# A change to a kernel

A Trainium2 kernel in raw Bass. Each change is traced through the code before it is run; then its result is given, and at the end why.

## The inputs

From the reference program:

~~~python
kernel_name = 'mk_dlrm_tower_d1_rec_r8_011a5e'
~~~

The reference program's inputs, by name, type and shape:

~~~text
r_dense_output: float32 [2048, 128]
ids: int32 [2048, 26]
tbl_0: float32 [1000, 128]
tbl_1: float32 [1250, 128]
tbl_2: float32 [12500, 128]
tbl_3: float32 [1250, 128]
tbl_4: float32 [125000, 128]
tbl_5: float32 [1250, 128]
tbl_6: float32 [12500, 128]
tbl_7: float32 [1000, 128]
tbl_8: float32 [1000, 128]
tbl_9: float32 [1250, 128]
tbl_10: float32 [1000, 128]
tbl_11: float32 [12500, 128]
tbl_12: float32 [1250, 128]
tbl_13: float32 [12500, 128]
tbl_14: float32 [1000, 128]
tbl_15: float32 [1250, 128]
tbl_16: float32 [12500, 128]
tbl_17: float32 [1000, 128]
tbl_18: float32 [1000, 128]
tbl_19: float32 [1000, 128]
tbl_20: float32 [12500, 128]
tbl_21: float32 [1250, 128]
tbl_22: float32 [1000, 128]
tbl_23: float32 [1000, 128]
tbl_24: float32 [1250, 128]
tbl_25: float32 [1000, 128]
W_top1: float32 [607, 512]
b_top1: float32 [512]
W_top2: float32 [512, 256]
b_top2: float32 [256]
W_top3: float32 [256, 1]
~~~

## The kernel

This version passes the check below.

~~~python
from contextlib import ExitStack
import concourse.bass as bass
from concourse import mybir
F32 = mybir.dt.float32
F32R = mybir.dt.float32r
U32 = mybir.dt.uint32
F16 = mybir.dt.float16
I32 = mybir.dt.int32
ALU = mybir.AluOpType
ACT = mybir.ActivationFunctionType
P = 128
D = 128
TABLE_ROWS = [1000, 1250, 12500, 1250, 125000, 1250, 12500, 1000, 1000, 1250, 1000, 12500, 1250,
              12500, 1000, 1250, 12500, 1000, 1000, 1000, 12500, 1250, 1000, 1000, 1250, 1000]
SELECTED = [0, 7, 8, 10, 14, 17, 18]
FETCHED = [f for f in range(len(TABLE_ROWS)) if f not in SELECTED]
SLOTS = [0] + [1 + f for f in SELECTED] + [1 + f for f in FETCHED]
F = len(SLOTS)
K_MAX = (F - 1) // 2
PAIRS = F * (F - 1) // 2
ZC = 3
ZK = PAIRS // ZC
SUB = 32
QUADS = P // SUB
GM = P - SUB + F
ROWS = 1000
CHUNKS = 8
CR = ROWS // CHUNKS
PARTS = 2
LEADING = 0xFFFFF000
STAGES = 4
RING = 3
NS = len(SELECTED)
NF = len(FETCHED)
S0 = 1 + NS
GROUP_SIZES = [4, 4, 4, 4, 2, 1]
GROUPS = [(S0 + sum(GROUP_SIZES[:g]), S0 + sum(GROUP_SIZES[:g + 1])) for g in range(len(GROUP_SIZES))]
NG = len(GROUPS)
assert GROUPS[-1][1] == F
GRAMS = 4
GB = SUB // GRAMS
TURNS = NG + 1
SKIPPED = 2
BANKS = 2
def group_turn(i, u, g):
    if isinstance(i, int) and i == 0:
        return SKIPPED + u * NG + g
    return i * (2 * TURNS) + (u * TURNS + (g + 1 if g else 0))
def pairs_turn(i, u, last=False):
    return i * (2 * TURNS) + (2 * TURNS + u if last else (u + 2) * TURNS + 1)
def turn_bank(u, g, first):
    return group_turn(0, u, g) % BANKS if first else (u * TURNS + (g + 1 if g else 0)) % BANKS
def pairs_bank(u, last):
    return pairs_turn(0, u, last) % BANKS
def pair_rows():
    first = {}
    n = D
    for a in range(F):
        for b in range(a + 1, F):
            first[a, b] = n
            n += 1
    rows = []
    for k in range(1, K_MAX + 1):
        for f in range(F):
            a, b = SLOTS[f], SLOTS[(f + k) % F]
            rows.append(first[min(a, b), max(a, b)])
    return rows
def tower(nc, dense_t, ids_fetched, ids_selected, tables, w1_pairs, w1_dense, w2, w3, b1, b2, out):
    B = dense_t.shape[1]
    H1 = w1_dense.shape[2]
    H2 = w2.shape[1]
    C1 = H1 // P
    N = 2 * P
    NP = B // N
    ROW = CHUNKS * D
    assert (C1, GRAMS, NG, NS) == (4, 4, 6, 7)
    with ExitStack() as ctx:
        def sb(name, shape, dt):
            return ctx.enter_context(nc.sbuf_tensor(name, shape, dt))
        def psum(name, shape):
            return ctx.enter_context(nc.psum_tensor(name, shape, F32))
        def sem(name):
            return ctx.enter_context(nc.semaphore(name))
        ident = sb("ident", [P, P], F32)
        row_i = sb("row_i", [CR, 1], I32)
        row_id = sb("row_id", [CR, 1], F32)
        w1z = sb("w1z", [ZK, ZC, H1], F32)
        w1ab = sb("w1ab", [P, 2, H1], F32)
        w1d = sb("w1d", [P, H1], F32)
        w2s = sb("w2s", [P, C1, H2], F32)
        b1s = sb("b1s", [P, C1], F32)
        w3s = sb("w3s", [P, H2], F32)
        b2s = sb("b2s", [P, H2], F32)
        parts = sb("parts", [CR, NS, PARTS, ROW], F32R)
        idx = sb("idx", [P, 2, NF], I32)
        rows = sb("rows", [P, 2, NF, D], F32)
        ids_b = sb("ids_b", [CR, NS, N], I32)
        ids_s = sb("ids_s", [CR, NS, N], F16)
        onehot = sb("onehot", [CR, RING, CHUNKS, N], F32R)
        staged = sb("staged", [P, S0, N], F32)
        feat = sb("feat", [P, 2, P, SUB], F32)
        gram = sb("gram", [P, 2, F, SUB], F32)
        z = sb("z", [P, 2, F + K_MAX, SUB], F32)
        pairs = sb("pairs", [P, 2, K_MAX, F], F32)
        zt = sb("zt", [P, ZC + 1, N], F32)
        h1 = sb("h1", [P, C1, N], F32)
        h2 = sb("h2", [P, 2, H2], F32)
        h2w = sb("h2w", [P, 2, H2], F32)
        y = sb("y", [P, B // P], F32)
        yt = sb("yt", [B // P, P], F32)
        staging = feat[0:CR, 1, :, :].rearrange("p s f -> p (s f)")
        tables_s = [staging[:, k * ROW:(k + 1) * ROW] for k in range(STAGES)]
        leading = [z[0:CR, :, :, :].rearrange("p u g f -> p (u g f)")[:, k * ROW:(k + 1) * ROW]
                   for k in range(2)]
        turn_ps = psum("turn_ps", [P, 2, 512])
        gram_ps = psum("gram_ps", [P, 2, GB * P])
        pick_ps = psum("pick_ps", [P, 512])[:, 0:N]
        mlp_ps = psum("mlp_ps", [P, 512])[:, 0:N]
        ids_in = [sem(f"ids_in{u}") for u in range(2)]
        rows_in = [[sem(f"rows_in{u}_{g}") for g in range(NG)] for u in range(2)]
        ids_b_in = sem("ids_b_in")
        staged_in = sem("staged_in")
        zt_in = sem("zt_in")
        table_in = [sem(f"table_in{o}") for o in range(NS)]
        w1z_in = sem("w1z_in")
        w1ab_in = sem("w1ab_in")
        mlp_in = sem("mlp_in")
        y_out = sem("y_out")
        pool_passed = sem("pool_passed")
        sp_passed = sem("sp_passed")
        ident_zero = sem("ident_zero")
        ident_done = sem("ident_done")
        row_i_done = sem("row_i_done")
        row_id_done = sem("row_id_done")
        feat_zero = sem("feat_zero")
        w1d_done = sem("w1d_done")
        leading_done = sem("leading_done")
        high_done = sem("high_done")
        low_done = sem("low_done")
        turned = sem("turned")
        turn_taken = sem("turn_taken")
        staged_taken = sem("staged_taken")
        ids_s_done = sem("ids_s_done")
        onehot_done = sem("onehot_done")
        picked = sem("picked")
        pick_taken = sem("pick_taken")
        grammed = sem("grammed")
        gram_taken = sem("gram_taken")
        z_done = sem("z_done")
        pairs_done = sem("pairs_done")
        hidden = sem("hidden")
        hidden_taken = sem("hidden_taken")
        second = sem("second")
        second_taken = sem("second_taken")
        scored = sem("scored")
        y_turned = sem("y_turned")
        yt_done = sem("yt_done")
        rows_free = TURNS * 2
        def columns(half):
            return slice(0, N) if half is None else slice(half * P, (half + 1) * P)
        block = ctx.enter_context(nc.Block())
        @block.sync
        def _(sp):
            def load_ids(i, u):
                sp.dma_start(idx[:, u, :], ids_fetched[bass.ds(i * N + u * P, P), :])\
                    .then_inc(ids_in[u], 16)
            def load_ids_b(i):
                sp.dma_start(ids_b[:, :, :], ids_selected[:, bass.ds(i * N, N)]
                             .rearrange("(a t) n -> a t n", a=1).to_broadcast([CR, NS, N]))\
                    .then_inc(ids_b_in, 16)
            def load_dense(i):
                sp.dma_start(staged[:, 0, :], dense_t[:, bass.ds(i * N, N)]).then_inc(staged_in, 16)
            def load_zt(i):
                sp.dma_start(zt[:, ZC, :], dense_t[:, bass.ds(i * N, N)]).then_inc(zt_in, 16)
            load_ids(0, 0)
            load_ids_b(0)
            def load_table(o):
                sp.dma_start(tables_s[o % STAGES], tables[SELECTED[o]].rearrange("(r c) d -> r (c d)", c=CHUNKS))\
                    .then_inc(table_in[o], 16)
            for o in range(STAGES):
                load_table(o)
                if o == 0:
                    load_ids(0, 1)
            load_dense(0)
            load_zt(0)
            for o in range(STAGES, NS):
                sp.wait_ge(low_done, o - STAGES + 1)
                load_table(o)
            sp.wait_ge(ids_s_done, 1)
            load_ids_b(1)
            sp.wait_ge(rows_in[0][NG // 2], 16 * (GROUPS[NG // 2][1] - GROUPS[NG // 2][0]))
            sp.dma_start(w1ab[:, :, :], w1_dense.rearrange("a k n -> k a n")).then_inc(w1ab_in, 16)
            sp.dma_start(w1z[:, :, :], w1_pairs.rearrange("(c k) n -> k c n", c=ZC)).then_inc(w1z_in, 16)
            sp.dma_start(w2s[:, :, :], w2.rearrange("(c k) n -> k c n", c=C1)).then_inc(mlp_in, 16)
            sp.dma_start(w3s[:, :], w3.to_broadcast([P, H2])).then_inc(mlp_in, 16)
            sp.dma_start(b1s[:, :], b1).then_inc(mlp_in, 16)
            sp.dma_start(b2s[:, :], b2.to_broadcast([P, H2])).then_inc(mlp_in, 16)
            last_group = 16 * (GROUPS[-1][1] - GROUPS[-1][0])
            def next_ids(i, u):
                sp.wait_ge(rows_in[u][NG - 1], i * last_group + last_group)
                sp.sem_inc(sp_passed, 1)
                load_ids(i + 1, u)
            def next_dense(i):
                sp.wait_ge(staged_taken, i * 2 + 2)
                sp.sem_inc(sp_passed, 1)
                load_dense(i + 1)
            def next_ids_b(i):
                sp.wait_ge(ids_s_done, i + 2)
                sp.sem_inc(sp_passed, 1)
                load_ids_b(i + 2)
            def pair(i):
                next_ids(i, 0)
                next_dense(i)
                next_ids(i, 1)
                sp.wait_ge(hidden, i * C1)
                sp.sem_inc(sp_passed, 1)
                load_zt(i)
            next_ids(0, 0)
            next_dense(0)
            next_ids(0, 1)
            next_ids_b(0)
            with sp.Fori(1, NP - 2) as i:
                pair(i)
                next_ids_b(i)
            pair(NP - 2)
            sp.wait_ge(hidden, (NP - 1) * C1)
            load_zt(NP - 1)
            sp.wait_ge(yt_done, 1)
            sp.dma_start(out.rearrange("(t p) a -> t (p a)", p=P), yt[:, :]).then_inc(y_out, 16)
            sp.wait_ge(y_out, 16)
        @block.gpsimd
        def _(pool):
            pool.memset(ident[:, :], 0.0).then_inc(ident_zero, 1)
            pool.wait_ge(ident_zero, 1)
            pool.affine_select(out=ident[:, :], in_=ident[:, :], compare_op=ALU.not_equal, fill=1.0,
                               base=0, pattern=[[-1, P]], channel_multiplier=1).then_inc(ident_done, 1)
            pool.iota(row_i[:, :], pattern=[[0, 1]], base=0, channel_multiplier=CHUNKS)\
                .then_inc(row_i_done, 1)
            with pool.Fori(0, NP) as i:
                for u in range(2):
                    pool.wait_ge(ids_in[u], i * 16 + 16)
                    pool.sem_inc(pool_passed, 1)
                    for g, (a, b) in enumerate(GROUPS):
                        pool.wait_ge(turned, i * (2 * TURNS) + (u * TURNS + g + SKIPPED + 1))
                        pool.sem_inc(pool_passed, 1)
                        for s in range(a, b):
                            n = s - S0
                            pool.indirect_dma_start(
                                rows[:, u, n, :], None, tables[FETCHED[n]],
                                bass.IndirectOffsetOnAxis(ap=idx[:, u, n:n + 1], axis=0))\
                                .then_inc(rows_in[u][g], 16)
        @block.tensor
        def _(pe):
            def turn_rows(i, u, g, first=False):
                a, b = GROUPS[g]
                bank = turn_bank(u, g, first)
                pe.wait_ge(rows_in[u][g], i * (16 * (b - a)) + 16 * (b - a))
                pe.wait_ge(turn_taken, group_turn(i, u, g) + 1)
                for s in range(a, b):
                    t = pe.transpose(turn_ps[:, bank, (s - a) * P:(s - a + 1) * P],
                                     rows[:, u, s - S0, :], ident[:, :])
                t.then_inc(turned, 1)
            def gram_blocks(i, u, c):
                if c == 0:
                    pe.wait_ge(turn_taken, group_turn(i, u, NG - 1) + (BANKS + 1))
                    pe.wait_ge(staged_taken, i * 2 + (u + 1))
                pe.wait_ge(gram_taken, i * (2 * GRAMS) + (u * GRAMS + c + 1))
                for k in range(GB):
                    j = c * GB + k
                    m = pe.matmul(gram_ps[0:GM, c % 2, k * P:k * P + QUADS * F]
                                  .rearrange("p (s g) -> p s g", s=QUADS),
                                  feat[:, u, j * QUADS:(j + 1) * QUADS, :].rearrange("d s f -> d (s f)")[:, 0:GM],
                                  feat[:, u, j * QUADS:(j + 1) * QUADS, 0:F],
                                  start=True, stop=True)
                m.then_inc(grammed, 1)
            def turn_pairs(i, u, last=False):
                pe.wait_ge(pairs_done, i * 2 + (u + 1))
                pe.wait_ge(turn_taken, pairs_turn(i, u, last) + 1)
                flat = pairs[:, u, :, :].rearrange("p k f -> p (k f)")
                for c in range(ZC):
                    t = pe.transpose(turn_ps[0:ZK, pairs_bank(u, last), c * P:(c + 1) * P],
                                     flat[:, c * ZK:(c + 1) * ZK], ident[:, :])
                t.then_inc(turned, 1)
            def pick(i, o):
                pe.wait_ge(onehot_done, i * NS + (o + 1))
                pe.wait_ge(pick_taken, i * NS + (o + 1))
                for c in range(CHUNKS):
                    for q in range(PARTS):
                        m = pe.matmul(pick_ps, parts[:, o, q, c * D:(c + 1) * D],
                                      onehot[:, o % RING, c, :], start=(c == 0 and q == 0),
                                      stop=(c == CHUNKS - 1 and q == PARTS - 1))
                m.then_inc(picked, 1)
            def layer1(i, n, ps=mlp_ps, half=None, last=False):
                x = columns(half)
                if n == 0:
                    pe.wait_ge(turn_taken, pairs_turn(i, 0 if half == 0 else 1, last) + (BANKS + 1))
                    pe.wait_ge(zt_in, i * 16 + 16)
                for c in range(ZC):
                    pe.matmul(ps[:, x], w1z[:, c, n * P:(n + 1) * P], zt[0:ZK, c, x],
                              start=(c == 0), stop=False)
                pe.matmul(ps[:, x], w1d[:, n * P:(n + 1) * P], zt[:, ZC, x],
                          start=False, stop=True).then_inc(hidden, 1)
            def layer1_in_turn(i, n):
                if n == 0:
                    pe.wait_ge(second_taken, i * 2 + 1)
                else:
                    pe.wait_ge(hidden_taken, i * C1 + n)
                layer1(i, n)
            def layer2(i, u, ps=mlp_ps):
                for c in range(C1):
                    m = pe.matmul(ps, h1[:, c, u * P:(u + 1) * P], w2s[:, c, :],
                                  start=(c == 0), stop=(c == C1 - 1))
                m.then_inc(second, 1)
            def layer2_in_turn(i, u):
                if u == 0:
                    pe.wait_ge(hidden_taken, i * C1 + C1)
                else:
                    pe.wait_ge(second_taken, i * 2 + 2)
                layer2(i, u)
            pe.sem_inc(turned, rows_free + SKIPPED)
            pe.wait_ge(ident_done, 1)
            for o in range(NS):
                if o < NG:
                    turn_rows(0, 0, o, first=True)
                pe.wait_ge(high_done, o + 1)
                pe.wait_ge(low_done, o + 1)
                pick(0, o)
            def pair(i, first=False):
                gram_blocks(i, 0, 0)
                turn_rows(i, 1, 0, first)
                gram_blocks(i, 0, 1)
                if not first:
                    turn_pairs(i - 1, 1)
                turn_rows(i, 1, 1, first)
                gram_blocks(i, 0, 2)
                if not first:
                    layer1_in_turn(i - 1, 0)
                turn_rows(i, 1, 2, first)
                gram_blocks(i, 0, 3)
                if not first:
                    layer1_in_turn(i - 1, 1)
                turn_rows(i, 1, 3, first)
                pick(i + 1, 0)
                if not first:
                    layer1_in_turn(i - 1, 2)
                turn_rows(i, 1, 4, first)
                pick(i + 1, 1)
                turn_rows(i, 1, 5, first)
                if not first:
                    layer1_in_turn(i - 1, 3)
                gram_blocks(i, 1, 0)
                pick(i + 1, 2)
                turn_rows(i + 1, 0, 0)
                gram_blocks(i, 1, 1)
                turn_pairs(i, 0)
                pick(i + 1, 3)
                turn_rows(i + 1, 0, 1)
                gram_blocks(i, 1, 2)
                pick(i + 1, 4)
                if not first:
                    layer2_in_turn(i - 1, 0)
                turn_rows(i + 1, 0, 2)
                gram_blocks(i, 1, 3)
                turn_rows(i + 1, 0, 3)
                pick(i + 1, 5)
                turn_rows(i + 1, 0, 4)
                pick(i + 1, 6)
                turn_rows(i + 1, 0, 5)
                if not first:
                    layer2_in_turn(i - 1, 1)
            pair(0, first=True)
            pe.wait_ge(w1z_in, 16)
            pe.wait_ge(w1d_done, 1)
            pe.wait_ge(mlp_in, 64)
            with pe.Fori(1, NP - 1) as i:
                pair(i)
            i = NP - 1
            gram_blocks(i, 0, 0)
            turn_rows(i, 1, 0)
            gram_blocks(i, 0, 1)
            turn_pairs(i - 1, 1)
            turn_rows(i, 1, 1)
            gram_blocks(i, 0, 2)
            pe.wait_ge(second_taken, (i - 1) * 2 + 1)
            layer1(i - 1, 0)
            turn_rows(i, 1, 2)
            gram_blocks(i, 0, 3)
            pe.wait_ge(pick_taken, NP * NS + 1)
            layer1(i - 1, 1, ps=pick_ps)
            turn_rows(i, 1, 3)
            pe.wait_ge(hidden_taken, (i - 1) * C1 + 1)
            layer1(i - 1, 2)
            turn_rows(i, 1, 4)
            pe.wait_ge(hidden_taken, (i - 1) * C1 + 2)
            layer1(i - 1, 3, ps=pick_ps)
            pe.wait_ge(hidden_taken, (i - 1) * C1 + C1)
            layer2(i - 1, 0)
            layer2(i - 1, 1, ps=pick_ps)
            turn_rows(i, 1, 5)
            gram_blocks(i, 1, 0)
            gram_blocks(i, 1, 1)
            turn_pairs(i, 0, last=True)
            gram_blocks(i, 1, 2)
            gram_blocks(i, 1, 3)
            pe.wait_ge(second_taken, i * 2)
            layer1(i, 0, half=0, last=True)
            pe.wait_ge(second_taken, i * 2 + 1)
            layer1(i, 1, ps=pick_ps, half=0)
            pe.wait_ge(hidden_taken, i * C1 + 1)
            layer1(i, 2, half=0)
            pe.wait_ge(hidden_taken, i * C1 + 2)
            layer1(i, 3, ps=pick_ps, half=0)
            turn_pairs(i, 1, last=True)
            pe.wait_ge(hidden_taken, i * C1 + C1)
            layer2(i, 0)
            layer1(i, 0, ps=pick_ps, half=1, last=True)
            pe.wait_ge(second_taken, i * 2 + 2)
            layer1(i, 1, half=1)
            pe.wait_ge(hidden_taken, (i + 1) * C1 + 1)
            layer1(i, 2, ps=pick_ps, half=1)
            pe.wait_ge(hidden_taken, (i + 1) * C1 + 2)
            layer1(i, 3, half=1)
            pe.wait_ge(hidden_taken, (i + 1) * C1 + C1)
            layer2(i, 1, ps=pick_ps)
            pe.wait_ge(scored, NP * 2)
            pe.transpose(mlp_ps[0:B // P, 0:P], y[:, :], ident[:, :]).then_inc(y_turned, 1)
        @block.vector
        def _(dve):
            def convert_ids(i):
                dve.wait_ge(ids_b_in, i * 16 + 16)
                dve.tensor_scalar(ids_s[:, :, :], ids_b[:, :, :], row_id[:, 0:1], None, ALU.subtract)\
                    .then_inc(ids_s_done, 1)
            def make_onehot(i, o, first=False):
                dve.wait_ge(ids_s_done, i + 1)
                if o >= RING:
                    dve.wait_ge(picked, i * NS + (o - RING + 1))
                elif not first:
                    before = max(k for k in range(NS) if k % RING == o)
                    dve.wait_ge(picked, i * NS - (NS - before - 1))
                for c in range(CHUNKS):
                    t = dve.tensor_scalar(onehot[:, o % RING, c, :], ids_s[:, o, :], float(c),
                                          None, ALU.is_equal)
                t.then_inc(onehot_done, 1)
            def make_parts(o):
                dve.wait_ge(table_in[o], 16)
                if o >= 2:
                    dve.wait_ge(high_done, o - 1)
                dve.tensor_scalar(leading[o % 2].bitcast(U32), tables_s[o % STAGES].bitcast(U32),
                                  LEADING, None, ALU.bitwise_and).then_inc(leading_done, 1)
                make_onehot(0, o, first=True)
                dve.wait_ge(leading_done, o + 1)
                dve.tensor_tensor(parts[:, o, 1, :], tables_s[o % STAGES], leading[o % 2], ALU.subtract)\
                    .then_inc(low_done, 1)
            def place_staged(i, u):
                dve.wait_ge(pick_taken, i * NS + (NS + 1))
                dve.wait_ge(staged_in, i * 16 + 16)
                dve.tensor_copy(feat[:, u, :, 0:S0].rearrange("d p s -> d s p"),
                                staged[:, :, u * P:(u + 1) * P]).then_inc(staged_taken, 1)
            def place_rows(i, u, g, first=False):
                a, b = GROUPS[g]
                dve.wait_ge(turned, group_turn(i, u, g) + (rows_free + 1))
                dve.tensor_copy(feat[:, u, :, a:b].rearrange("d p s -> d s p"),
                                turn_ps[:, turn_bank(u, g, first), 0:(b - a) * P]
                                .rearrange("d (s p) -> d s p", p=P)).then_inc(turn_taken, 1)
            def make_z(i, u):
                dve.wait_ge(gram_taken, i * (2 * GRAMS) + ((u + 1) * GRAMS + 2))
                dve.transpose(z[:, u, 0:F, :], gram[:, u, :, :])
                dve.transpose(z[:, u, F:F + K_MAX, :], gram[:, u, 0:K_MAX, :]).then_inc(z_done, 1)
                dve.wait_ge(z_done, i * 2 + (u + 3))
                flat = z[:, u, :, :].rearrange("p g f -> p (g f)")
                diagonals = bass.AP(flat.tensor, flat.offset + SUB,
                                    [list(flat.ap[0]), [SUB, K_MAX], [SUB + 1, F]])
                dve.tensor_copy(pairs[:, u, :, :], diagonals).then_inc(pairs_done, 1)
            def place_pairs(i, u, last=False):
                dve.wait_ge(turned, pairs_turn(i, u, last) + (rows_free + 1))
                dve.tensor_copy(zt[0:ZK, 0:ZC, u * P:(u + 1) * P].rearrange("k c (j s) -> k c s j", s=QUADS),
                                turn_ps[0:ZK, pairs_bank(u, last), 0:ZC * P]
                                .rearrange("k (c s j) -> k c s j", c=ZC, s=QUADS))\
                    .then_inc(turn_taken, 1)
            dve.sem_inc(turn_taken, BANKS + SKIPPED)
            for u in range(2):
                dve.memset(gram[:, u, :, :], 0.0).then_inc(z_done, 1)
            dve.memset(feat[:, 0, :, F:SUB], 0.0).then_inc(feat_zero, 1)
            dve.wait_ge(row_i_done, 1)
            dve.tensor_copy(row_id[:, :], row_i[:, :]).then_inc(row_id_done, 1)
            dve.wait_ge(row_id_done, 1)
            convert_ids(0)
            for o in range(NS):
                make_parts(o)
                if 1 <= o <= NG:
                    place_rows(0, 0, o - 1, first=True)
            place_staged(0, 0)
            dve.memset(feat[:, 1, :, F:SUB], 0.0).then_inc(feat_zero, 1)
            def score(i, u, ps=mlp_ps):
                dve.wait_ge(second, i * 2 + (u + 1))
                dve.tensor_tensor(h2[:, u, :], ps, b2s[:, :], ALU.add).then_inc(second_taken, 1)
                dve.wait_ge(second_taken, i * 2 + (u + 2))
                dve.scalar_tensor_tensor(h2w[:, u, :], h2[:, u, :], 0.0, w3s[:, :], ALU.max, ALU.mult,
                                         accum_out=y[:, bass.ds(i * 2 + u, 1)]).then_inc(scored, 1)
            def pair(i, first=False):
                place_staged(i, 1)
                convert_ids(i + 1)
                place_rows(i, 1, 0, first)
                make_onehot(i + 1, 0)
                if not first:
                    place_pairs(i - 1, 1)
                place_rows(i, 1, 1, first)
                make_onehot(i + 1, 1)
                place_rows(i, 1, 2, first)
                make_onehot(i + 1, 2)
                place_rows(i, 1, 3, first)
                make_z(i, 0)
                place_rows(i, 1, 4, first)
                place_rows(i, 1, 5, first)
                make_onehot(i + 1, 3)
                if first:
                    dve.wait_ge(w1ab_in, 16)
                    dve.tensor_tensor(w1d[:, :], w1ab[:, 0, :], w1ab[:, 1, :], ALU.add).then_inc(w1d_done, 1)
                place_rows(i + 1, 0, 0)
                make_onehot(i + 1, 4)
                place_pairs(i, 0)
                place_rows(i + 1, 0, 1)
                make_onehot(i + 1, 5)
                place_rows(i + 1, 0, 2)
                if not first:
                    score(i - 1, 0)
                make_onehot(i + 1, 6)
                place_rows(i + 1, 0, 3)
                place_rows(i + 1, 0, 4)
                place_rows(i + 1, 0, 5)
                place_staged(i + 1, 0)
                make_z(i, 1)
                if not first:
                    score(i - 1, 1)
            dve.sem_inc(second_taken, 1)
            pair(0, first=True)
            dve.wait_ge(mlp_in, 64)
            with dve.Fori(1, NP - 1) as i:
                pair(i)
            i = NP - 1
            place_staged(i, 1)
            place_rows(i, 1, 0)
            place_pairs(i - 1, 1)
            for g in range(1, 4):
                place_rows(i, 1, g)
            make_z(i, 0)
            place_rows(i, 1, 4)
            score(i - 1, 0)
            score(i - 1, 1, ps=pick_ps)
            place_rows(i, 1, 5)
            place_pairs(i, 0, last=True)
            make_z(i, 1)
            place_pairs(i, 1, last=True)
            score(i, 0)
            score(i, 1, ps=pick_ps)
            dve.wait_ge(y_turned, 1)
            dve.tensor_copy(yt[:, :], mlp_ps[0:B // P, 0:P]).then_inc(yt_done, 1)
        @block.scalar
        def _(act):
            def keep_grams(i, u, c):
                if c == 0:
                    act.wait_ge(z_done, i * 2 + (u + 1))
                act.wait_ge(grammed, i * (2 * GRAMS) + (u * GRAMS + c + 1))
                blocks = gram_ps[:, c % 2, :].rearrange("p (j x) -> p j x", j=GB)
                for s in range(QUADS):
                    q = slice(s * SUB, s * SUB + F)
                    t = act.activation(gram[q, u, :, c * GB:(c + 1) * GB].rearrange("p g j -> p j g"),
                                       blocks[q, :, s * F:(s + 1) * F], ACT.Copy)
                t.then_inc(gram_taken, 1)
            def keep_pick(i, o):
                act.wait_ge(picked, i * NS + (o + 1))
                act.activation(staged[:, 1 + o, :], pick_ps, ACT.Copy).then_inc(pick_taken, 1)
            def keep_hidden(i, n, ps=mlp_ps, half=None):
                x = columns(half)
                act.wait_ge(hidden, i * C1 + (n + 1 + (C1 if half == 1 else 0)))
                act.activation(h1[:, n, x], ps[:, x], ACT.Relu, bias=b1s[:, n:n + 1]).then_inc(hidden_taken, 1)
            act.sem_inc(gram_taken, 2)
            act.sem_inc(pick_taken, 1)
            for o in range(NS):
                act.wait_ge(leading_done, o + 1)
                act.activation(parts[:, o, 0, :], leading[o % 2], ACT.Copy).then_inc(high_done, 1)
                if o > 0:
                    keep_pick(0, o - 1)
            keep_pick(0, NS - 1)
            def pair(i, first=False):
                keep_grams(i, 0, 0)
                keep_grams(i, 0, 1)
                keep_grams(i, 0, 2)
                if not first:
                    keep_hidden(i - 1, 0)
                keep_grams(i, 0, 3)
                if not first:
                    keep_hidden(i - 1, 1)
                act.wait_ge(staged_taken, i * 2 + 2)
                keep_pick(i + 1, 0)
                if not first:
                    keep_hidden(i - 1, 2)
                keep_pick(i + 1, 1)
                if not first:
                    keep_hidden(i - 1, 3)
                keep_grams(i, 1, 0)
                keep_pick(i + 1, 2)
                keep_grams(i, 1, 1)
                keep_pick(i + 1, 3)
                keep_grams(i, 1, 2)
                keep_pick(i + 1, 4)
                keep_grams(i, 1, 3)
                keep_pick(i + 1, 5)
                keep_pick(i + 1, 6)
            pair(0, first=True)
            act.wait_ge(mlp_in, 64)
            with act.Fori(1, NP - 1) as i:
                pair(i)
            i = NP - 1
            keep_grams(i, 0, 0)
            keep_grams(i, 0, 1)
            keep_grams(i, 0, 2)
            keep_hidden(i - 1, 0)
            keep_grams(i, 0, 3)
            keep_hidden(i - 1, 1, ps=pick_ps)
            keep_hidden(i - 1, 2)
            keep_hidden(i - 1, 3, ps=pick_ps)
            for c in range(GRAMS):
                keep_grams(i, 1, c)
            for half in range(2):
                for n in range(C1):
                    keep_hidden(i, n, ps=pick_ps if (n + half) % 2 else mlp_ps, half=half)
def kernel(**inputs):
    import numpy as np
    import concourse.bacc as bacc
    from concourse.bass_utils import run_bass_kernel_spmd as run
    a = {k: np.asarray(v) for k, v in inputs.items()}
    ids, w1 = a["ids"], a["W_top1"]
    arrays = {
        "dense_t": a["r_dense_output"].T,
        "ids_fetched": ids[:, FETCHED],
        "ids_selected": ids[:, SELECTED].T,
        "w1_pairs": w1[pair_rows()],
        "w1_dense": np.stack([w1[:D], w1[D + PAIRS:]]),
        "w2": a["W_top2"],
        "w3": a["W_top3"].reshape(1, -1),
        "b1": a["b_top1"].reshape(-1, P).T,
        "b2": a["b_top2"].reshape(1, -1),
    }
    arrays |= {f"tbl_{f}": a[f"tbl_{f}"] for f in range(len(TABLE_ROWS))}
    arrays = {k: np.ascontiguousarray(v) for k, v in arrays.items()}
    nc = bacc.Bacc("TRN2", target_bir_lowering=False, num_devices=1)
    ap = {k: nc.dram_tensor(k, v.shape, mybir.dt.from_np(v.dtype), kind="ExternalInput").ap()
          for k, v in arrays.items()}
    out = nc.dram_tensor("y_out_dram", (ids.shape[0], 1), F32, kind="ExternalOutput").ap()
    tower(nc, ap["dense_t"], ap["ids_fetched"], ap["ids_selected"],
          [ap[f"tbl_{f}"] for f in range(len(TABLE_ROWS))], ap["w1_pairs"], ap["w1_dense"],
          ap["w2"], ap["w3"], ap["b1"], ap["b2"], out)
    return run(nc, [arrays], core_ids=[0]).results[0]["y_out_dram"]
~~~

## The check

Each version is built for the chip and then run in the instruction-level simulator with its race detector on. The run must end, and the outputs must be finite and agree with the reference within bounds. A version can fail by a data race, a semaphore race, a deadlock, NaN or inf, wrong values, a read of memory that it has not written, or a refusal by the build. The simulator fills memory that was never written with NaN and refuses most reads of bytes that still belong to an earlier tile. The race detector takes semaphore waits and drains, with what follows from them, as order. Queue order serves between TensorE's matmuls and transposes, except in the row-tile case below; on another engine it does not order a compute instruction's write after an earlier compute instruction's read, whatever the distance. It also counts as data races, when nothing orders them, two engines on one PSUM bank and 32-partition quadrant, reads included; two matmuls from different row tiles of one tiling mode into one bank and quadrant; and two Pool instructions in which different Q7 cores both read or both write the same 16 partitions, the cores being counted from each operand's start partition. A wait on an engine's compute instruction covers its earlier compute instructions. Most reads of SBUF or PSUM bytes last written under another tensor's name are refused, padding included.

## Change 1, to the kernel above

~~~diff
--- before.py
+++ after.py
@@ -15,6 +15,7 @@
 SELECTED = [0, 7, 8, 10, 14, 17, 18]
 FETCHED = [f for f in range(len(TABLE_ROWS)) if f not in SELECTED]
 SLOTS = [0] + [1 + f for f in SELECTED] + [1 + f for f in FETCHED]
+LATE = SELECTED[5:]
 F = len(SLOTS)
 K_MAX = (F - 1) // 2
 PAIRS = F * (F - 1) // 2
@@ -31,6 +32,8 @@
 STAGES = 4
 RING = 3
 NS = len(SELECTED)
+NL = len(LATE)
+NE = NS - NL
 NF = len(FETCHED)
 S0 = 1 + NS
 GROUP_SIZES = [4, 4, 4, 4, 2, 1]
@@ -73,7 +76,7 @@
     N = 2 * P
     NP = B // N
     ROW = CHUNKS * D
-    assert (C1, GRAMS, NG, NS) == (4, 4, 6, 7)
+    assert (C1, GRAMS, NG, NS, NL) == (4, 4, 6, 7, 2)
     with ExitStack() as ctx:
         def sb(name, shape, dt):
             return ctx.enter_context(nc.sbuf_tensor(name, shape, dt))
@@ -92,7 +95,8 @@
         w3s = sb("w3s", [P, H2], F32)
         b2s = sb("b2s", [P, H2], F32)
         parts = sb("parts", [CR, NS, PARTS, ROW], F32R)
-        idx = sb("idx", [P, 2, NF], I32)
+        idx = sb("idx", [P, 2, NF + NL], I32)
+        late_rows = sb("late_rows", [P, 2, NL, D], F32)
         rows = sb("rows", [P, 2, NF, D], F32)
         ids_b = sb("ids_b", [CR, NS, N], I32)
         ids_s = sb("ids_s", [CR, NS, N], F16)
@@ -112,12 +116,15 @@
         tables_s = [staging[:, k * ROW:(k + 1) * ROW] for k in range(STAGES)]
         leading = [z[0:CR, :, :, :].rearrange("p u g f -> p (u g f)")[:, k * ROW:(k + 1) * ROW]
                    for k in range(2)]
+        late_table = h1[0:CR, :, :].rearrange("p c n -> p (c n)")
+        late_leading = sb("late_leading", [CR, ROW], F32)[:, :]
         turn_ps = psum("turn_ps", [P, 2, 512])
         gram_ps = psum("gram_ps", [P, 2, GB * P])
         pick_ps = psum("pick_ps", [P, 512])[:, 0:N]
         mlp_ps = psum("mlp_ps", [P, 512])[:, 0:N]
         ids_in = [sem(f"ids_in{u}") for u in range(2)]
         rows_in = [[sem(f"rows_in{u}_{g}") for g in range(NG)] for u in range(2)]
+        late_in = [sem(f"late_in{u}") for u in range(2)]
         ids_b_in = sem("ids_b_in")
         staged_in = sem("staged_in")
         zt_in = sem("zt_in")
@@ -137,6 +144,8 @@
         leading_done = sem("leading_done")
         high_done = sem("high_done")
         low_done = sem("low_done")
+        late_turned = sem("late_turned")
+        late_taken = sem("late_taken")
         turned = sem("turned")
         turn_taken = sem("turn_taken")
         staged_taken = sem("staged_taken")
@@ -175,7 +184,7 @@
             load_ids(0, 0)
             load_ids_b(0)
             def load_table(o):
-                sp.dma_start(tables_s[o % STAGES], tables[SELECTED[o]].rearrange("(r c) d -> r (c d)", c=CHUNKS))\
+                sp.dma_start(tables_s[o % STAGES] if o < NE else late_table, tables[SELECTED[o]].rearrange("(r c) d -> r (c d)", c=CHUNKS))\
                     .then_inc(table_in[o], 16)
             for o in range(STAGES):
                 load_table(o)
@@ -183,9 +192,10 @@
                     load_ids(0, 1)
             load_dense(0)
             load_zt(0)
-            for o in range(STAGES, NS):
+            for o in range(STAGES, NE):
                 sp.wait_ge(low_done, o - STAGES + 1)
                 load_table(o)
+            load_table(NE)
             sp.wait_ge(ids_s_done, 1)
             load_ids_b(1)
             sp.wait_ge(rows_in[0][NG // 2], 16 * (GROUPS[NG // 2][1] - GROUPS[NG // 2][0]))
@@ -218,6 +228,9 @@
             next_ids(0, 0)
             next_dense(0)
             next_ids(0, 1)
+            for o in range(NE + 1, NS):
+                sp.wait_ge(low_done, o)
+                load_table(o)
             next_ids_b(0)
             with sp.Fori(1, NP - 2) as i:
                 pair(i)
@@ -236,19 +249,28 @@
                                base=0, pattern=[[-1, P]], channel_multiplier=1).then_inc(ident_done, 1)
             pool.iota(row_i[:, :], pattern=[[0, 1]], base=0, channel_multiplier=CHUNKS)\
                 .then_inc(row_i_done, 1)
-            with pool.Fori(0, NP) as i:
-                for u in range(2):
-                    pool.wait_ge(ids_in[u], i * 16 + 16)
+            def fetch(to, u, n, table, landed):
+                pool.indirect_dma_start(to, None, tables[table],
+                                        bass.IndirectOffsetOnAxis(ap=idx[:, u, n:n + 1], axis=0))\
+                    .then_inc(landed, 16)
+            def fetch_tile(i, u, first=False):
+                pool.wait_ge(ids_in[u], i * 16 + 16)
+                if not first:
                     pool.sem_inc(pool_passed, 1)
-                    for g, (a, b) in enumerate(GROUPS):
+                for g, (a, b) in enumerate(GROUPS):
+                    if not first:
                         pool.wait_ge(turned, i * (2 * TURNS) + (u * TURNS + g + SKIPPED + 1))
                         pool.sem_inc(pool_passed, 1)
-                        for s in range(a, b):
-                            n = s - S0
-                            pool.indirect_dma_start(
-                                rows[:, u, n, :], None, tables[FETCHED[n]],
-                                bass.IndirectOffsetOnAxis(ap=idx[:, u, n:n + 1], axis=0))\
-                                .then_inc(rows_in[u][g], 16)
+                    for s in range(a, b):
+                        fetch(rows[:, u, s - S0, :], u, s - S0, FETCHED[s - S0], rows_in[u][g])
+                    if first and g == NG // 2:
+                        for n in range(NL):
+                            fetch(late_rows[:, u, n, :], u, NF + n, LATE[n], late_in[u])
+            for u in range(2):
+                fetch_tile(0, u, first=True)
+            with pool.Fori(1, NP) as i:
+                for u in range(2):
+                    fetch_tile(i, u)
         @block.tensor
         def _(pe):
             def turn_rows(i, u, g, first=False):
@@ -317,14 +339,28 @@
                 else:
                     pe.wait_ge(second_taken, i * 2 + 2)
                 layer2(i, u)
+            def turn_late(u):
+                pe.wait_ge(late_in[u], 16 * NL)
+                if u > 0:
+                    pe.wait_ge(late_taken, u)
+                for n in range(NL):
+                    t = pe.transpose(mlp_ps[:, n * P:(n + 1) * P], late_rows[:, u, n, :], ident[:, :])
+                t.then_inc(late_turned, 1)
+            def wait_parts(o):
+                pe.wait_ge(high_done, o + 1)
+                pe.wait_ge(low_done, o + 1)
             pe.sem_inc(turned, rows_free + SKIPPED)
             pe.wait_ge(ident_done, 1)
-            for o in range(NS):
-                if o < NG:
-                    turn_rows(0, 0, o, first=True)
-                pe.wait_ge(high_done, o + 1)
-                pe.wait_ge(low_done, o + 1)
+            for o in range(NE):
+                turn_rows(0, 0, o, first=True)
+                if o == NG - 2:
+                    turn_late(0)
+                wait_parts(o)
                 pick(0, o)
+            pe.wait_ge(picked, NE)
+            pe.sem_inc(picked, NL)
+            for g in range(NE, NG):
+                turn_rows(0, 0, g, first=True)
             def pair(i, first=False):
                 gram_blocks(i, 0, 0)
                 turn_rows(i, 1, 0, first)
@@ -340,6 +376,8 @@
                 if not first:
                     layer1_in_turn(i - 1, 1)
                 turn_rows(i, 1, 3, first)
+                if first:
+                    turn_late(1)
                 pick(i + 1, 0)
                 if not first:
                     layer1_in_turn(i - 1, 2)
@@ -361,9 +399,13 @@
                     layer2_in_turn(i - 1, 0)
                 turn_rows(i + 1, 0, 2)
                 gram_blocks(i, 1, 3)
+                if first:
+                    wait_parts(5)
+                pick(i + 1, 5)
                 turn_rows(i + 1, 0, 3)
-                pick(i + 1, 5)
                 turn_rows(i + 1, 0, 4)
+                if first:
+                    wait_parts(6)
                 pick(i + 1, 6)
                 turn_rows(i + 1, 0, 5)
                 if not first:
@@ -441,19 +483,22 @@
                     t = dve.tensor_scalar(onehot[:, o % RING, c, :], ids_s[:, o, :], float(c),
                                           None, ALU.is_equal)
                 t.then_inc(onehot_done, 1)
-            def make_parts(o):
+            def cut_leading(o, table, to):
                 dve.wait_ge(table_in[o], 16)
-                if o >= 2:
-                    dve.wait_ge(high_done, o - 1)
-                dve.tensor_scalar(leading[o % 2].bitcast(U32), tables_s[o % STAGES].bitcast(U32),
-                                  LEADING, None, ALU.bitwise_and).then_inc(leading_done, 1)
-                make_onehot(0, o, first=True)
+                dve.tensor_scalar(to.bitcast(U32), table.bitcast(U32), LEADING, None, ALU.bitwise_and)\
+                    .then_inc(leading_done, 1)
+            def make_low(o, table, cut):
                 dve.wait_ge(leading_done, o + 1)
-                dve.tensor_tensor(parts[:, o, 1, :], tables_s[o % STAGES], leading[o % 2], ALU.subtract)\
-                    .then_inc(low_done, 1)
-            def place_staged(i, u):
+                dve.tensor_tensor(parts[:, o, 1, :], table, cut, ALU.subtract).then_inc(low_done, 1)
+            def place_late(u):
+                dve.wait_ge(late_turned, u + 1)
+                dve.tensor_copy(staged[:, 1 + NE:S0, u * P:(u + 1) * P],
+                                mlp_ps[:, 0:NL * P].rearrange("d (s p) -> d s p", p=P)).then_inc(late_taken, 1)
+            def place_staged(i, u, first=False):
                 dve.wait_ge(pick_taken, i * NS + (NS + 1))
                 dve.wait_ge(staged_in, i * 16 + 16)
+                if first:
+                    dve.wait_ge(late_taken, u + 1)
                 dve.tensor_copy(feat[:, u, :, 0:S0].rearrange("d p s -> d s p"),
                                 staged[:, :, u * P:(u + 1) * P]).then_inc(staged_taken, 1)
             def place_rows(i, u, g, first=False):
@@ -485,11 +530,21 @@
             dve.tensor_copy(row_id[:, :], row_i[:, :]).then_inc(row_id_done, 1)
             dve.wait_ge(row_id_done, 1)
             convert_ids(0)
-            for o in range(NS):
-                make_parts(o)
-                if 1 <= o <= NG:
+            for o in range(NE):
+                if o >= 2:
+                    dve.wait_ge(high_done, o - 1)
+                cut_leading(o, tables_s[o % STAGES], leading[o % 2])
+                make_onehot(0, o, first=True)
+                make_low(o, tables_s[o % STAGES], leading[o % 2])
+                if o > 0:
                     place_rows(0, 0, o - 1, first=True)
-            place_staged(0, 0)
+            dve.wait_ge(onehot_done, NE)
+            dve.sem_inc(onehot_done, NL)
+            place_rows(0, 0, NE - 1, first=True)
+            place_late(0)
+            for g in range(NE, NG):
+                place_rows(0, 0, g, first=True)
+            place_staged(0, 0, first=True)
             dve.memset(feat[:, 1, :, F:SUB], 0.0).then_inc(feat_zero, 1)
             def score(i, u, ps=mlp_ps):
                 dve.wait_ge(second, i * 2 + (u + 1))
@@ -498,17 +553,20 @@
                 dve.scalar_tensor_tensor(h2w[:, u, :], h2[:, u, :], 0.0, w3s[:, :], ALU.max, ALU.mult,
                                          accum_out=y[:, bass.ds(i * 2 + u, 1)]).then_inc(scored, 1)
             def pair(i, first=False):
-                place_staged(i, 1)
-                convert_ids(i + 1)
                 place_rows(i, 1, 0, first)
-                make_onehot(i + 1, 0)
-                if not first:
+                if not first:
+                    place_staged(i, 1)
                     place_pairs(i - 1, 1)
                 place_rows(i, 1, 1, first)
+                convert_ids(i + 1)
+                make_onehot(i + 1, 0)
+                place_rows(i, 1, 2, first)
                 make_onehot(i + 1, 1)
-                place_rows(i, 1, 2, first)
+                place_rows(i, 1, 3, first)
                 make_onehot(i + 1, 2)
-                place_rows(i, 1, 3, first)
+                if first:
+                    place_late(1)
+                    place_staged(i, 1, first)
                 make_z(i, 0)
                 place_rows(i, 1, 4, first)
                 place_rows(i, 1, 5, first)
@@ -521,10 +579,18 @@
                 place_pairs(i, 0)
                 place_rows(i + 1, 0, 1)
                 make_onehot(i + 1, 5)
+                if first:
+                    cut_leading(5, late_table, late_leading)
                 place_rows(i + 1, 0, 2)
+                if first:
+                    make_low(5, late_table, late_leading)
                 if not first:
                     score(i - 1, 0)
                 make_onehot(i + 1, 6)
+                if first:
+                    dve.wait_ge(high_done, 6)
+                    cut_leading(6, late_table, late_leading)
+                    make_low(6, late_table, late_leading)
                 place_rows(i + 1, 0, 3)
                 place_rows(i + 1, 0, 4)
                 place_rows(i + 1, 0, 5)
@@ -574,14 +640,18 @@
                 x = columns(half)
                 act.wait_ge(hidden, i * C1 + (n + 1 + (C1 if half == 1 else 0)))
                 act.activation(h1[:, n, x], ps[:, x], ACT.Relu, bias=b1s[:, n:n + 1]).then_inc(hidden_taken, 1)
+            def make_high(o, cut):
+                act.wait_ge(leading_done, o + 1)
+                act.activation(parts[:, o, 0, :], cut, ACT.Copy).then_inc(high_done, 1)
             act.sem_inc(gram_taken, 2)
             act.sem_inc(pick_taken, 1)
-            for o in range(NS):
-                act.wait_ge(leading_done, o + 1)
-                act.activation(parts[:, o, 0, :], leading[o % 2], ACT.Copy).then_inc(high_done, 1)
+            for o in range(NE):
+                make_high(o, leading[o % 2])
                 if o > 0:
                     keep_pick(0, o - 1)
-            keep_pick(0, NS - 1)
+            keep_pick(0, NE - 1)
+            act.wait_ge(pick_taken, NE + 1)
+            act.sem_inc(pick_taken, NL)
             def pair(i, first=False):
                 keep_grams(i, 0, 0)
                 keep_grams(i, 0, 1)
@@ -604,7 +674,11 @@
                 keep_pick(i + 1, 3)
                 keep_grams(i, 1, 2)
                 keep_pick(i + 1, 4)
+                if first:
+                    make_high(5, late_leading)
                 keep_grams(i, 1, 3)
+                if first:
+                    make_high(6, late_leading)
                 keep_pick(i + 1, 5)
                 keep_pick(i + 1, 6)
             pair(0, first=True)
@@ -633,7 +707,7 @@
     ids, w1 = a["ids"], a["W_top1"]
     arrays = {
         "dense_t": a["r_dense_output"].T,
-        "ids_fetched": ids[:, FETCHED],
+        "ids_fetched": ids[:, FETCHED + LATE],
         "ids_selected": ids[:, SELECTED].T,
         "w1_pairs": w1[pair_rows()],
         "w1_dense": np.stack([w1[:D], w1[D + PAIRS:]]),
~~~

### Trace

1. Hunks. Constants: `LATE` = [17, 18], NL=2, NE=5. `idx` grows to 21 columns; new `late_rows`, `late_leading`; `late_table` is a view of `h1` (125 x 1024). New semaphores `late_in[u]`, `late_turned`, `late_taken`. SP: tables 5, 6 load into `late_table`. Pool: trip 0 peeled without `turned` waits, late gathers added. PE: `turn_late` into `mlp_ps`, five prologue picks, `sem_inc(picked, 2)`, `wait_parts(5/6)` in the first pair. DVE: `make_parts` split, `place_late`, `sem_inc(onehot_done, 2)`, `pair` reordered for all trips. ACT: `make_high`, `sem_inc(pick_taken, 2)`. Host: wider ids.

2. SBUF bytes per partition (H1=512, H2=256 from `mlp_ps` width 256): ident 512, w1z 6144, w1ab 4096, w1d 2048, w2s 4096, w3s and b2s 2048, parts 57344, rows 19456, ids_b 7168, ids_s 3584, onehot 24576, staged 8192, feat 32768, gram 6912, z 10240, pairs 2808, zt 4096, h1 4096, h2 and h2w 4096, yt 512: about 204,800, plus small tiles. New: 2048 + 4096 + 16 = 6160; idx 168; total about 211,150 with row ids and b1s, plus `y` (at most 512 since B//P ≤ 128). The Trainium skill's "SBUF — State Buffer" gives about 208 KiB usable = 212,992. It fits by over 1 KiB.

3. Pool. Removed waits at i=0: `turned` ≥ u*7+g+3 ≤ 15, already met by the initial 16, so nothing is lost. `idx` reload: `next_ids(0,u)` waits only `rows_in[u][5]`. Do the late gathers still read `idx[:, u, 19:21]` then? They signal `late_in[u]`, not `rows_in[u][5]`. They are issued after group 3, before groups 4 and 5. Groups 0 to 4 in the passing code are likewise on other semaphores, and no `turned` wait at i=0 covered them, so the detector evidently takes the index read as done once a later gather of that queue completes; the late gathers sit earlier in that same queue than group 5. Closed on that, with slight doubt.

4. Bumped semaphores. PE: `wait_ge(picked,5)` then +2 gives 7. Waiters on `picked` in the prologue: ACT `keep_pick(0,0)` to `keep_pick(0,3)` ≥1 to ≥4 and `keep_pick(0,4)` ≥5, DVE `make_onehot(0,3)` ≥1, `(0,4)` ≥2. The bump follows all five increments, so these are unambiguous. `make_onehot(1,0)`: before=6, ≥7-0=7; slot 0 last read by `pick(0,3)`, covered. `(1,1)`: before=4, ≥5; `(1,2)`: before=5, ≥6, met by the bump jumping 5 to 7, one increment. `onehot_done` and `pick_taken` bumps follow the same form: wait for the full count, then add. `place_staged(0,0)` ≥8: 1+5+2=8. `pick(1,0)` waits `pick_taken` ≥8 and `onehot_done` ≥8. Counts agree.

5. `turn_late`. `mlp_ps` 256 columns, one bank. PE `turn_late(0)` at o=4 after `turn_rows(0,0,4)`, which needs `turn_taken` ≥ 2+4+1=7: initial 4 plus `place_rows` g0..g2; g2 is placed in DVE o=3. Fine. `place_late(0)` writes `staged[:,6:8,0:128]`, first writer; `place_staged(0,0)` waits `late_taken` ≥1. `turn_rows(0,0,5)` needs 8 (g3, DVE o=4). `turn_late(1)` waits `late_taken` ≥1. First `layer1_in_turn(0,0)` into `mlp_ps` follows later DVE `turn_taken` waits, covering `place_late(1)`.

6. `staging` aliases `feat[:,1]`. First pair now writes `place_rows(0,1,0)` to feat 1 first. Earlier readers: `cut_leading`/`make_low` on DVE. `make_low(4)` completion: PE `wait_parts(4)` precedes the turn that `place_rows` waits on via `turned`. The memset of `feat[:,1,:,27:32]`: after `place_staged(0,0)` waits `pick_taken` ≥8, following `pick(0,4)`, following `low_done` 5. Covered. Memset against gram reads of feat 1: later `turn_taken` covers it. `leading` in `z`: `make_z(0,0)` follows grams, after `high_done` 5 on PE.

7. Reordered steady `pair`: deadlock? PE order: gram(i,0,0), turn(1,0), gram(0,1), turn_pairs(i-1,1), turn(1,1), gram(0,2), layer1, turn(1,2), gram(0,3), layer1, turn(1,3), pick(i+1,0). DVE: place_rows(1,0), place_staged, place_pairs, place_rows(1,1), convert, onehot0, place_rows(1,2), onehot1 (picked ≥ 7(i+1)-2, old), place_rows(1,3), onehot2, make_z. `pick(i+1,0)` needs onehot0: done. `convert_ids(i+1)` needs SP `load_ids_b(i+1)`, issued after `ids_s_done` ≥ i+1. WAR on `ids_s`: `make_onehot(i,6)` reads; `place_staged(i,0)` waited `pick_taken` covering `pick(i,6)`. `place_staged(i,1)` and `place_rows(i,1,0)` overwrite feat 1 read by gram(i-1,1,*): `make_z(i-1,1)` waited for those. No cycle.

8. First pair, DVE versus ACT. ACT waits `staged_taken` ≥2 before `keep_pick(1,0)`; DVE gives it after `place_late(1)`, needing `turn_late(1)` after `turn_rows(0,1,3)`, needing `late_in[1]`. Reachable. `pick(1,1)` needs `pick_taken` ≥9; fine. `convert_ids(1)` needs `load_ids_b(1)`; SP issues `load_table(4)` after `low_done` ≥1, then table 5, then it. Fine.

9. SP: `next_ids(0,0)`, `next_dense(0)` (`staged_taken` ≥2), `next_ids(0,1)`, then `low_done` ≥6, table 6, `next_ids_b(0)`. `low_done` 6 comes from `make_low(5)`, after DVE `place_rows(1,0,0..2)`. These need Pool i=1,u=0 gathers: `ids_in[0]` ≥32 issued earlier; `turned` ≥14+g+3, i.e. groups u0 turned (16+g+1), met. Good. Table 6 overwrites `late_table` after `make_low(5)`, which covers `cut_leading(5)`.

10. PE/ACT/DVE around parts 5, 6. ACT: keep_pick(1,4), make_high(5), keep_grams(0,1,3), make_high(6), keep_pick(1,5), keep_pick(1,6). PE: pick(1,4), turn(1,0,2), gram(0,1,3), wait_parts(5), pick(1,5), turn(1,0,3). DVE: onehot5 (picked ≥10), cut(5), place_rows(1,0,2), low(5), onehot6 (picked ≥11), wait `high_done` ≥6, cut(6) waits `table_in[6]`, low(6), place_rows(1,0,3). `make_high(6)` needs cut(6), which needs nothing from `keep_pick(1,5)`. `turn_rows(1,0,3)` needs `turn_taken` ≥ 14+4+1=19: count 4+12=16, then g0 17, pairs 18, g1 19. `turn(1,0,4)` needs 20 (g2). `wait_parts(6)`, then `pick(1,6)` needs `pick_taken` ≥14, from `keep_pick(1,5)` after `make_high(6)`. No cycle. `late_leading` rewrite by cut(6): ACT read covered by `high_done` ≥6. DVE read by `make_low(5)`: is it ordered before cut(6)? The DVE waits on `picked` ≥11, `high_done` ≥6, `table_in[6]`. `table_in[6]` follows SP's `low_done` ≥6 wait, so it is covered transitively. Closed.

11. Prologue `leading[o%2]` rewrite at o versus `make_low(o-2)`: `make_low(o-1)` waits only `leading_done`; `cut_leading(o-1)` was issued after `make_low(o-2)`, and waiting on it covers earlier DVE instructions, but that wait comes before cut(o). Ordered.

12. `h1` write by `keep_hidden(0,0)` against `make_low(6)` read: PE `wait_parts(6)` precedes layer1, which signals `hidden`. Same tensor name for `late_table`. `pick(1,5)` moved before `turn_rows(i+1,0,3)` in steady trips: needs onehot5, which DVE issues before `place_rows(·,0,2)`; `pick_taken` from `keep_pick(4)`. Fine. `staged[6:8]` overwrite by `keep_pick(1,5)` and `keep_pick(1,6)` follows `staged_taken` ≥2. `score(i-1,0)` unaffected. Values: gathered rows transposed are exact; slots 6, 7 match tables 17, 18. `next_ids_b(0)` delayed: `convert_ids(2)` comes later.

13. No certain fault appears. The riskiest accesses are the `late_leading` rewrite, closed through `sp.wait_ge(low_done, o)` and `table_in[6]`, the `idx` reload against the late gathers, and the SBUF margin of about 1 KiB. The forecast is a pass.

Verdict before the run: it passes the check (chance of passing: 72 in 100).

### Result

The version passed the check.

## Why change 1 passed

A near version failed with a semaphore race:

~~~text
SemaphoreRace: Activation (I-2073) waits for semaphore $148 picked >= 5, which can be met by PE (I-611) (incremented it to 5) and also by PE (I-612) (incremented it to 7): on hardware the wait may pass after either.
~~~

From that version to this one:

~~~diff
--- before.py
+++ after.py
@@ -358,4 +358,5 @@
                 wait_parts(o)
                 pick(0, o)
+            pe.wait_ge(picked, NE)
             pe.sem_inc(picked, NL)
             for g in range(NE, NG):
@@ -538,4 +539,5 @@
                 if o > 0:
                     place_rows(0, 0, o - 1, first=True)
+            dve.wait_ge(onehot_done, NE)
             dve.sem_inc(onehot_done, NL)
             place_rows(0, 0, NE - 1, first=True)
@@ -649,4 +651,5 @@
                     keep_pick(0, o - 1)
             keep_pick(0, NE - 1)
+            act.wait_ge(pick_taken, NE + 1)
             act.sem_inc(pick_taken, NL)
             def pair(i, first=False):
~~~

The most fragile spot is the counter padding. The prologue now runs only five picks, so `pe.sem_inc(picked, NL)` lifts `picked` from 5 to 7 to keep the `i * NS` counts valid.

The rule comes from the Trainium skill's "PSUM — Partial Sum Buffer": a sequencer-only increment waits for earlier instructions to be dispatched, not completed. The message agrees with it.

`keep_pick(0, NE - 1)` waits `picked >= 5`, likely I-2073. I-611 is likely the last matmul of `pick(0, 4)`, and I-612 the bump. Without a wait before it, the bump can take 4 to 6 while that matmul is in flight. ScalarE would then copy a partial `pick_ps`.

`pe.wait_ge(picked, NE)` holds the bump until the fifth pick completes, so only that pick can meet the wait for 5.

`dve.wait_ge(onehot_done, NE)` and `act.wait_ge(pick_taken, NE + 1)` guard the other two bumps the same way (5 to 7, 6 to 8). Their removal alone is not run.

The `sem_inc` lines on counted semaphores in the kernel before the change, such as `act.sem_inc(pick_taken, 1)`, stand before any engine increment of that semaphore, so nothing is in flight there.

The trace in hindsight. Step 4 decided it: "The bump follows all five increments", with ACT's wait for 5 named, which is the wait in the near version's message. Step 13 did not list that spot among the riskiest.

Step 2 rested on `H2` taken from `mlp_ps` width and on a bound for `B`. Its listed sum recounts to 204,792 bytes, and the pass settles that the kernel fits.

Step 3 rested on a guess, "the detector evidently takes the index read as done". The pass shows that the detector accepts the `idx` reload after the late gathers, and settles nothing about the chip.

To carry over. When a change skips loop trips and pads a counting semaphore with `sem_inc`, check that the padding is ordered before the real increments, or after them, as when the same engine first waits for their full count, or after each wait that it could meet. Then test each waiter's value against the counts just below and inside the jump.
